# A change to a kernel

A Trainium2 kernel in raw Bass. Each change is traced through the code before it is run; then its result is given, and at the end why.

## The inputs

From the reference program:

~~~python
kernel_name = 'mk_dlrm_tower_d1_rec_r8_4334e6'
~~~

The reference program's inputs, by name, type and shape:

~~~text
dense_ctx: float32 [512, 16]
ids: int32 [512, 27]
tbl_0: float32 [125000, 128]
tbl_1: float32 [12500, 128]
tbl_2: float32 [12500, 128]
tbl_3: float32 [1250, 128]
tbl_4: float32 [12500, 128]
tbl_5: float32 [1000, 128]
tbl_6: float32 [12500, 128]
tbl_7: float32 [1250, 128]
tbl_8: float32 [1250, 128]
tbl_9: float32 [12500, 128]
tbl_10: float32 [1000, 128]
tbl_11: float32 [12500, 128]
tbl_12: float32 [1000, 128]
tbl_13: float32 [1250, 128]
tbl_14: float32 [12500, 128]
tbl_15: float32 [1250, 128]
tbl_16: float32 [1250, 128]
tbl_17: float32 [1250, 128]
tbl_18: float32 [1250, 128]
tbl_19: float32 [12500, 128]
tbl_20: float32 [1250, 128]
tbl_21: float32 [1250, 128]
tbl_22: float32 [1250, 128]
tbl_23: float32 [1000, 128]
tbl_24: float32 [1000, 128]
tbl_25: float32 [1000, 128]
tbl_26: float32 [1250, 128]
W_top1: float32 [367, 512]
b_top1: float32 [512]
W_top2: float32 [512, 256]
b_top2: float32 [256]
W_top3: float32 [256, 1]
~~~

## The kernel

This version passes the check below.

~~~python
import concourse.bass as bass
from concourse import mybir
from contextlib import ExitStack
def dlrm_tower(nc, dense_rows, ids, picked_ids, gathered_tables, picked_tables,
               w1_chunks, b1_cols, w2, b2_cols, w3_cols, out):
    fp32 = mybir.dt.float32
    fp32r = mybir.dt.float32r
    i32 = mybir.dt.int32
    ALU = mybir.AluOpType
    ACT = mybir.ActivationFunctionType
    P = 128
    FG = len(gathered_tables) - LATE
    FP, B = picked_ids.shape
    F = FG + FP
    D = gathered_tables[0].shape[1]
    T = B // P
    S = 2
    G = P // S
    H = 4 // S
    R = P // H
    Q = S * H
    GH = G // H
    QUADS = []
    TILE_QUADS = []
    for t in range(T):
        features = FG + (LATE if t == 0 else 0)
        QUADS += [(t, list(range(f, min(f + 4, features)))) for f in range(0, features, 4)]
        TILE_QUADS.append(len(QUADS))
    NQ = len(QUADS)
    def looked_up(k):
        return slice(P if k >= FP - LATE else 0, B)
    def how_many(k):
        return B - looked_up(k).start
    GB = 16 // S
    GU = 2 * GB
    U = GH // GU
    DN = dense_rows.shape[0]
    NC = len(CHUNKS)
    PAIR_ROWS = [sum(end - first for step, offset, first, end in chunk) for chunk in CHUNKS]
    DENSE_IN = 2
    DH = DN // DENSE_IN
    ROWS = [n + (DH if c < DENSE_IN else 0) for c, n in enumerate(PAIR_ROWS)]
    N1 = w2.shape[0] // P
    N2 = w2.shape[1] // P
    ORDER = [0, 2, 1, 3]
    V = P
    CH = [t.shape[0] // V for t in picked_tables]
    CM = max(CH)
    WARM_UP = 14
    BY_ACT = [2 if chunks == min(CH) and k > 0 else 3 for k, chunks in enumerate(CH)]
    HOT_SPLIT = 3
    TABLES = 3
    RING = 10
    DUE = [1, 2, 3, 4, 5, 6, 7, 8, 9]
    PROGRESS_AT = [0, 0, 0, 0, 1, 2, 3, 4, 5, 7, 8, 9, 10, 12, 13, 14, 15, 16, 17, 18, 20,
                   21, 22, 23, 24, 25, 26, 27, 28, 29, 30, 31, 32, 33, 34, 35, 36, 37, 38, 39, 40,
                   42, 43, 44, 45, 47, 48, 49, 51, 52, 53, 54, 56, 56, 58, 58, 60, 61, 62, 63, 64, 66]
    DURING_PICKS = len(DUE)
    BY_CHUNK = (0, T - 1)
    L1_SIGNALS = [0, N1, N1 + 2, N1 + 4]
    SP_READS = [(0, 1), (0, 1, 2), (0, 1, 2), (0,)]
    ACT_READS = [(2,), (), (), (1,)]
    POOL_READS = (2,)
    ctx = ExitStack()
    with ctx:
        def sb(name, shape, dt=fp32):
            return ctx.enter_context(nc.sbuf_tensor(name, shape, dt))
        def pb(name, shape, dt=fp32):
            return ctx.enter_context(nc.psum_tensor(name, shape, dt))
        def sem(name):
            return ctx.enter_context(nc.semaphore(name))
        ids_sb = sb("ids_sb", [P, T * FG + LATE], i32)
        pick_ids = sb("pick_ids", [V, TABLES, B], i32)
        row_int = sb("row_int", [V, 2, CM], i32)
        row_no = sb("row_no", [V, 2, CM])
        table = sb("table", [V, TABLES, CM, D])
        parts = sb("parts", [V, 2, 2, CM, D], fp32r)
        hot = sb("hot", [V, 2, CM, B], fp32r)
        ident = sb("ident", [P, P])
        rows = sb("rows", [P, RING, 4, D])
        ET = sb("ET", [P, T, G, F, S])
        gram = sb("gram", [P, 2, S, F, GH])
        zT = sb("zT", [P, T, NC, P])
        w1_sb = sb("w1_sb", [P, NC, N1 * P])
        w2_sb = sb("w2_sb", [P, N1, N2 * P])
        w3_sb = sb("w3_sb", [P, N2])
        b1_sb = sb("b1_sb", [P, N1])
        b2_sb = sb("b2_sb", [P, N2])
        h1 = sb("h1", [P, N1, P])
        h2 = sb("h2", [P, N2, P])
        y_sb = table[0:1, 0, 0:B // D, :].rearrange("o a d -> o (a d)")
        psT = pb("psT", [P, 2, 4, P])
        psG = pb("psG", [P, 2, 2, 512])
        psH = pb("psH", [P, 2, 4, P])
        def h1_psum(t, n):
            return psG[:, n // 2, n % 2, 0:P] if t in BY_CHUNK else psH[:, n // 2, n % 2, :]
        def h2_psum(t, n):
            return psH[:, n, 2, :] if t == T - 1 else psH[:, 0, 2 + n, :]
        def y_psum(t):
            return psH[0:1, 0 if t == T - 1 else 1, 3, :]
        def picked_psum(k):
            if k == FP - 2:
                return psH[:, 0, 0:T - 1, :].rearrange("p t s -> p (t s)")
            return psG[:, 0, 0, 0:B - P] if k == FP - 1 else psG[:, k % 2, 0, :]
        psN = psH[:, 1, 0, 0:2 * CM].rearrange("p (x c) -> p x c", x=2)
        grams = nc.dram_tensor("pair_grams", (T, S, G, F * GH), fp32, kind="Internal").ap()
        ids_in = sem("ids_in")
        banks_zero = sem("banks_zero")
        ident_zero = sem("ident_zero")
        ident_ready = sem("ident_ready")
        w1_in = sem("w1_in")
        w2_in = sem("w2_in")
        small_in = sem("small_in")
        dense_in = sem("dense_in")
        gathered = [sem(f"gathered_{n}") for n in range(NQ)]
        pick_ids_in = [sem(f"pick_ids_in_{k}") for k in range(FP)]
        row_int_ready = sem("row_int_ready")
        row_no_ready = sem("row_no_ready")
        table_in = [sem(f"table_in_{k}") for k in range(FP)]
        distance_ready = sem("distance_ready")
        last_hot_ready = sem("last_hot_ready")
        hot_ready = sem("hot_ready")
        high_ready = sem("high_ready")
        first_half_ready = sem("first_half_ready")
        low_ready = sem("low_ready")
        filled = sem("filled")
        picked = sem("picked")
        progress = sem("progress")
        picked_out = sem("picked_out")
        et_dve = sem("et_dve")
        et_act = sem("et_act")
        multiplied = [sem(f"multiplied_{h}") for h in range(H)]
        gram_dve = sem("gram_dve")
        gram_act = sem("gram_act")
        gram_out = [sem(f"gram_out_{t}") for t in range(T)]
        chunk_in = [[sem(f"chunk_in_{t}_{c}") for c in range(NC)] for t in range(T)]
        l1_done = sem("l1_done")
        l2_done = sem("l2_done")
        l3_done = sem("l3_done")
        h1_dve = sem("h1_dve")
        h1_act = sem("h1_act")
        h2_dve = sem("h2_dve")
        h2_act = sem("h2_act")
        y_ready = sem("y_ready")
        out_done = sem("out_done")
        def write_gram(eng, t, s):
            eng.dma_start(grams[t, s, :, :], gram[s:P:S, t % 2, s, :, :].rearrange("q j g -> q (j g)")
                          ).then_inc(gram_out[t], 16)
        def wait_written(eng, t):
            eng.wait_ge(gram_out[t], 16 * S)
        def read_pairs(eng, t, c):
            r = 0
            for step, offset, first, end in CHUNKS[c]:
                n = end - first
                src = grams[t, :, :, :].rearrange("s (h i) x -> (s h) (i x)", h=H)
                src = src[:, 0:step * GH * end].rearrange("q (m k g) -> k m q g", k=step, g=GH)
                eng.dma_start(zT[r:r + n, t, c, :].rearrange("r (q g) -> r q g", q=Q),
                              src[offset, first:end, :, :]).then_inc(chunk_in[t][c], 16)
                r += n
        def row_number(k, c):
            return row_no[:, int(CH[k] != min(CH)), c:c + 1]
        BY_DVE = [n >= DURING_PICKS and n % 2 == 0 for n in range(NQ)]
        def wait_copied(eng, n):
            if sum(BY_DVE[:n]):
                eng.wait_ge(et_dve, sum(BY_DVE[:n]))
            if n - sum(BY_DVE[:n]):
                eng.wait_ge(et_act, n - sum(BY_DVE[:n]))
        def quad_views(n):
            t, fs = QUADS[n]
            return (ET[:, t, :, fs[0]:fs[-1] + 1, :],
                    psT[:, n % 2, 0:len(fs), :].rearrange("d f (s g) -> d g f s", s=S))
        def unit_views(m, bank):
            t, u = divmod(m, U)
            g = GU * u + GB * bank
            return (gram[:, t % 2, :, :, g:g + GB].rearrange("p s j g -> p g j s"),
                    psG[:, m % 2, bank, 0:GB * S * F].rearrange("p (g j s) -> p g j s", j=F, s=S))
        def units(t):
            return [("unit", U * t + u) for u in range(U)]
        def quads(a, b):
            return [("quad", n) for n in range(a, b)]
        def mlp(t):
            return [("layer1", t), ("layer2", t), ("layer2_end", t)]
        steps = units(0) + [("write", 0), ("prepare", FP - 1), ("pick", FP - 2)] + quads(9, 10) + [("pick", FP - 1)]
        steps += quads(10, 12) + [("read", 0)] + units(1) + [("write", 1), ("layer1", 0)] + quads(12, 13)
        steps += [("layer2", 0), ("layer2_end", 0), ("unit", 2 * U), ("layer3", 0), ("unit", 2 * U + 1), ("write", 2)]
        steps += quads(13, 14) + [("layer1", 1)] + quads(14, 16) + [("layer2", 1), ("layer2_end", 1)]
        steps += quads(16, 17) + [("layer3", 1)] + units(3) + [("write", 3)]
        steps += mlp(2) + [("read", T - 1), ("layer3", T - 2), ("chunk", 0), ("chunk", 1), ("chunk", 2),
                           ("relu1", T - 1), ("layer2", T - 1), ("layer3", T - 1)]
        block = ctx.enter_context(nc.Block())
        @block.sync
        def _(sp):
            sp.dma_start(ids_sb[:, :], ids).then_inc(ids_in, 16)
            for k in range(FP):
                if k >= TABLES:
                    sp.wait_ge(hot_ready, 2 * (k - TABLES + 1))
                    sp.wait_ge(last_hot_ready, k - TABLES + 1)
                if k > 0:
                    sp.dma_start(pick_ids[:, k % TABLES, :], picked_ids[k].partition_broadcast(V)
                                 ).then_inc(pick_ids_in[k], 16)
                if k >= TABLES:
                    sp.wait_ge(low_ready, 2 * (k - TABLES + 1))
                sp.dma_start(table[:, k % TABLES, 0:CH[k], :],
                             picked_tables[k].rearrange("(p c) d -> p c d", c=CH[k])).then_inc(table_in[k], 16)
                if k == TABLES - 1:
                    for c in range(DENSE_IN):
                        sp.dma_start(zT[PAIR_ROWS[c]:ROWS[c], :, c, :],
                                     dense_rows[DH * c:DH * (c + 1), :].rearrange("k (t p) -> k t p", p=P)).then_inc(dense_in, 16)
                    sp.dma_start(b1_sb[:, :], b1_cols).then_inc(small_in, 16)
                    sp.dma_start(b2_sb[:, :], b2_cols).then_inc(small_in, 16)
                    sp.dma_start(w3_sb[:, :], w3_cols).then_inc(small_in, 16)
            sp.wait_ge(hot_ready, 2 * (FP - 1))
            sp.dma_start(w1_sb[:, :, :], w1_chunks).then_inc(w1_in, 16)
            for t in range(T):
                sp.wait_ge(gram_dve, U * (t + 1))
                sp.wait_ge(gram_act, U * (t + 1))
                write_gram(sp, t, 0)
                wait_written(sp, t)
                for c in SP_READS[t]:
                    read_pairs(sp, t, c)
                if t == 0:
                    sp.dma_start(w2_sb[:, :, :], w2.rearrange("(k p) n -> p k n", p=P)).then_inc(w2_in, 16)
            sp.wait_ge(y_ready, T)
            sp.dma_start(out.rearrange("b o -> o b"), y_sb[:, :]).then_inc(out_done, 16)
            sp.wait_ge(out_done, 16)
        @block.gpsimd
        def _(pool):
            pool.memset(ident[:, :], 0.0).then_inc(ident_zero, 1)
            pool.wait_ge(ident_zero, 1)
            pool.affine_select(out=ident[:, :], in_=ident[:, :], compare_op=ALU.not_equal, fill=1.0, base=0,
                               pattern=[[-1, P]], channel_multiplier=1).then_inc(ident_ready, 1)
            for x, chunks in enumerate((min(CH), max(CH))):
                pool.iota(row_int[:, x, :], pattern=[[1, CM]], base=0, channel_multiplier=chunks
                          ).then_inc(row_int_ready, 1)
            pool.wait_ge(row_int_ready, 2)
            pool.wait_ge(ids_in, 16)
            number = 0
            for n in range(NQ):
                t, fs = QUADS[n]
                if n >= RING:
                    pool.wait_ge(filled, n - RING + 1)
                for x, f in enumerate(fs):
                    if PROGRESS_AT[number] > 0:
                        pool.wait_ge(progress, PROGRESS_AT[number])
                    pool.indirect_dma_start(
                        out=rows[:, n % RING, x, :], out_offset=None, in_=gathered_tables[f],
                        in_offset=bass.IndirectOffsetOnAxis(ap=ids_sb[:, number:number + 1], axis=0),
                    ).then_inc(gathered[n], 16)
                    number += 1
            wait_written(pool, T - 1)
            for c in POOL_READS:
                read_pairs(pool, T - 1, c)
        @block.tensor
        def _(pe):
            def transposes(n):
                fs = QUADS[n][1]
                pe.wait_ge(gathered[n], 16 * len(fs))
                if n >= 2:
                    wait_copied(pe, n - 1)
                for x, f in enumerate(fs):
                    last = pe.transpose(psT[:, n % 2, x, :], rows[:, n % RING, x, :], ident[:, :])
                last.then_inc(filled, 1)
            def pick(k):
                if k == FP - 1:
                    pe.wait_ge(gram_dve, 1)
                elif k >= 2:
                    pe.wait_ge(picked_out, k - 1)
                for x, ready in enumerate((high_ready, low_ready)):
                    if k == 0 and x == 0:
                        pe.wait_ge(first_half_ready, 1)
                    elif x == 0:
                        pe.wait_ge(ready, k + 1)
                    for c in range(CH[k]):
                        if x == 1 and c in (0, CH[k] // 2):
                            pe.wait_ge(ready, 2 * k + (1 if c == 0 else 2))
                        if k == 0 and x == 0 and c == CH[k] // 2:
                            pe.wait_ge(high_ready, 1)
                        if x == 0:
                            if c in (0, HOT_SPLIT):
                                pe.wait_ge(hot_ready, 2 * k + (1 if c == 0 else 2))
                            elif c == CH[k] - BY_ACT[k]:
                                pe.wait_ge(last_hot_ready, k + 1)
                        last = pe.matmul(picked_psum(k), parts[:, k % 2, x, c, :], hot[:, k % 2, c, looked_up(k)],
                                         start=x == 0 and c == 0, stop=x == 1 and c == CH[k] - 1)
                        if c == CH[k] // 2 - 1 or c == CH[k] - 1 - x:
                            last.then_inc(progress, 1)
                last.then_inc(picked, 1)
            def product_unit(m):
                t, u = divmod(m, U)
                if u == 0:
                    wait_copied(pe, TILE_QUADS[t])
                if m == 0:
                    pe.wait_ge(picked_out, FP - LATE)
                    pe.wait_ge(banks_zero, 1)
                if m == U:
                    pe.wait_ge(picked_out, FP)
                for bank in range(2):
                    if m >= 2:
                        pe.wait_ge(gram_act if bank else gram_dve, m - 1)
                    for x in range(GB):
                        for h in range(H):
                            group = ET[:, t, GH * h + GU * u + GB * bank + x, :, :].rearrange("d f s -> d (f s)")
                            last = pe.matmul(psG[R * h:R * h + S * F, m % 2, bank, S * F * x:S * F * (x + 1)],
                                             group, group, start=True, stop=True)
                            if x == GB - 1:
                                last.then_inc(multiplied[h], 1)
                            if x == GB // 2 - 1 and h == H - 1:
                                last.then_inc(progress, 1)
            def layer1(t):
                for c in range(NC):
                    pe.wait_ge(chunk_in[t][c], 16 * len(CHUNKS[c]))
                if t > 0:
                    pe.wait_ge(y_ready, t)
                for n in range(N1):
                    for c in range(NC):
                        last = pe.matmul(h1_psum(t, n), w1_sb[0:ROWS[c], c, P * n:P * (n + 1)],
                                         zT[0:ROWS[c], t, c, :], start=c == 0, stop=c == NC - 1)
                        if c == 0:
                            last.then_inc(progress, 1)
                    if n % 2 == 1:
                        last.then_inc(l1_done, 1)
            def layer1_chunk(t, c):
                products = U * (T if t == T - 1 else 2)
                if c == 0 and t == 0:
                    pe.wait_ge(w1_in, 16)
                    pe.wait_ge(dense_in, 16 * DENSE_IN)
                pe.wait_ge(chunk_in[t][c], 16 * len(CHUNKS[c]))
                for n in ORDER if c == NC - 1 else range(N1):
                    if c == 0:
                        pe.wait_ge(gram_act if n % 2 else gram_dve, products - 1 + n // 2)
                    last = pe.matmul(h1_psum(t, n), w1_sb[0:ROWS[c], c, P * n:P * (n + 1)],
                                     zT[0:ROWS[c], t, c, :], start=c == 0, stop=c == NC - 1)
                    if c == NC - 1:
                        last.then_inc(l1_done, 1)
                    elif n == N1 - 1:
                        last.then_inc(progress, 1)
            def layer2(t, outputs):
                if t == 0:
                    pe.wait_ge(w2_in, 16)
                if t not in BY_CHUNK:
                    pe.wait_ge(h1_dve, 2 * (t + 1))
                    order = [(k, n) for n in outputs for k in range(N1)]
                else:
                    order = [(k, n) for n in outputs for k in ORDER]
                first, end = order[0][0], order[-1][0]
                for k, n in order:
                    if n == 0:
                        pe.wait_ge(h1_dve if k < 2 else h1_act, 2 * t + 1 + k % 2)
                    last = pe.matmul(h2_psum(t, n), w2_sb[:, k, P * n:P * (n + 1)], h1[:, k, :],
                                     start=k == first, stop=k == end)
                    if k == end:
                        last.then_inc(l2_done, 1)
                    elif k == first:
                        last.then_inc(progress, 1)
            def layer3(t):
                if t == 0:
                    pe.wait_ge(small_in, 48)
                elif t < T - 1:
                    pe.wait_ge(y_ready, t)
                for k in range(N2):
                    if k == 1 and t == T - 1:
                        pe.wait_ge(h2_act, 1)
                    else:
                        pe.wait_ge(h2_dve, N2 * t + k + 1)
                    last = pe.matmul(y_psum(t), w3_sb[:, k:k + 1], h2[:, k, :], start=k == 0, stop=k == N2 - 1)
                last.then_inc(l3_done, 1)
            pe.wait_ge(ident_ready, 1)
            for x in range(WARM_UP):
                pe.matmul(psH[:, 0, 0, :], ident[:, :], ident[:, :], start=True, stop=True)
            for x in range(FP - LATE):
                pick(x)
                for n in range(DURING_PICKS):
                    if DUE[n] == x:
                        transposes(n)
            for step, x in steps:
                if step == "pick":
                    pick(x)
                elif step == "unit":
                    product_unit(x)
                elif step == "quad":
                    transposes(x)
                elif step == "layer1" and x in BY_CHUNK:
                    for c in range(NC):
                        layer1_chunk(x, c)
                elif step == "layer1":
                    layer1(x)
                elif step == "layer2":
                    layer2(x, range(1 if x < T - 1 else N2))
                elif step == "layer2_end":
                    layer2(x, range(1, N2))
                elif step == "layer3":
                    layer3(x)
                elif step == "chunk":
                    layer1_chunk(T - 1, x)
        @block.vector
        def _(dve):
            def quad_copy(n):
                if BY_DVE[n]:
                    dve.wait_ge(filled, n + 1)
                    dve.tensor_copy(*quad_views(n)).then_inc(et_dve, 1)
            def make_hot(k):
                dve.wait_ge(pick_ids_in[k], 16)
                if k >= 2:
                    dve.wait_ge(picked, k - 1)
                own = CH[k] - BY_ACT[k]
                for first, end in ((0, HOT_SPLIT), (HOT_SPLIT, own)):
                    shape = [V, end - first, how_many(k)]
                    numbers = psN[:, int(CH[k] != min(CH)), first:end]
                    dve.tensor_tensor(hot[:, k % 2, first:end, looked_up(k)], pick_ids[:, k % TABLES, looked_up(k)].unsqueeze(1).to_broadcast(shape),
                                      numbers.unsqueeze(2).to_broadcast(shape), ALU.is_equal).then_inc(hot_ready, 1)
            def split_low(k):
                dve.wait_ge(high_ready, k + 1)
                half = CH[k] // 2
                for first, end in ((0, half), (half, CH[k])):
                    dve.tensor_tensor(parts[:, k % 2, 1, first:end, :], table[:, k % TABLES, first:end, :],
                                      parts[:, k % 2, 0, first:end, :], ALU.subtract).then_inc(low_ready, 1)
            def unit_copies(m):
                if m // U >= 2:
                    wait_written(dve, m // U - 2)
                for h in range(H):
                    dve.wait_ge(multiplied[h], 2 * m + 1)
                dve.tensor_copy(*unit_views(m, 0)).then_inc(gram_dve, 1)
            def relu1(t):
                for n in range(2):
                    dve.wait_ge(l1_done, L1_SIGNALS[t] + 1 + (2 * n if t in BY_CHUNK else 0))
                    dve.tensor_scalar(h1[:, n, :], h1_psum(t, n), b1_sb[:, n:n + 1], 0.0, ALU.add, ALU.max
                                      ).then_inc(h1_dve, 1)
            def relu2(t):
                if t < T - 1:
                    dve.wait_ge(l2_done, N2 * (t + 1))
                else:
                    dve.wait_ge(l2_done, N2 * t + 1)
                for n in range(N2 if t < T - 1 else 1):
                    dve.tensor_scalar(h2[:, n, :], h2_psum(t, n), b2_sb[:, n:n + 1], 0.0, ALU.add, ALU.max
                                      ).then_inc(h2_dve, 1)
            def take_y(t):
                dve.wait_ge(l3_done, t + 1)
                dve.tensor_copy(y_sb[:, P * t:P * (t + 1)], y_psum(t)).then_inc(y_ready, 1)
            dve.memset(psG[:, :, 1, :], 0.0).then_inc(banks_zero, 1)
            dve.wait_ge(row_no_ready, 2)
            for k in range(FP - 1):
                make_hot(k)
                split_low(k)
            dve.wait_ge(small_in, 48)
            for step, x in steps:
                if step == "prepare":
                    make_hot(x)
                    split_low(x)
                elif step == "unit":
                    unit_copies(x)
                elif step == "quad":
                    quad_copy(x)
                elif step in ("layer1", "relu1"):
                    relu1(x)
                elif step == "layer2_end" or step == "layer2" and x == T - 1:
                    relu2(x)
                elif step == "layer3":
                    take_y(x)
        @block.scalar
        def _(act):
            def quad_copy(n):
                if not BY_DVE[n]:
                    act.wait_ge(filled, n + 1)
                    act.copy(*quad_views(n)).then_inc(et_act, 1)
            def pick_copy(k):
                act.wait_ge(picked, k + 1)
                tiles = how_many(k) // P
                act.copy(ET[:, T - tiles:T, :, F - 1 - k, :], picked_psum(k).rearrange("d (t s g) -> d t g s", t=tiles, s=S)
                         ).then_inc(picked_out, 1)
            def split_high(k):
                act.wait_ge(table_in[k], 16)
                if k >= 2:
                    act.wait_ge(picked, k - 1)
                half = CH[k] // 2
                if k == 0:
                    act.copy(parts[:, k % 2, 0, 0:half, :], table[:, k % TABLES, 0:half, :]).then_inc(first_half_ready, 1)
                    act.copy(parts[:, k % 2, 0, half:CH[k], :], table[:, k % TABLES, half:CH[k], :]).then_inc(high_ready, 1)
                else:
                    act.copy(parts[:, k % 2, 0, 0:CH[k], :], table[:, k % TABLES, 0:CH[k], :]).then_inc(high_ready, 1)
            def make_last_hot(k, first=0, end=None):
                act.wait_ge(pick_ids_in[k], 16)
                for c in range(CH[k] - BY_ACT[k], CH[k])[first:end]:
                    act.activation(hot[:, k % 2, c, looked_up(k)], pick_ids[:, k % TABLES, looked_up(k)], ACT.Abs, bias=row_number(k, c),
                                   scale=-1.0).then_inc(distance_ready, 1)
            def finish_last_hot(k):
                act.wait_ge(distance_ready, sum(BY_ACT[:k + 1]))
                last = hot[:, k % 2, CH[k] - BY_ACT[k]:CH[k], looked_up(k)]
                act.activation(last, last, ACT.Relu, bias=1.0, scale=-1.0).then_inc(last_hot_ready, 1)
            def unit_copies(m):
                if m // U >= 2:
                    wait_written(act, m // U - 2)
                for h in range(H):
                    act.wait_ge(multiplied[h], 2 * m + 2)
                act.copy(*unit_views(m, 1)).then_inc(gram_act, 1)
            def write_half(t):
                act.wait_ge(gram_dve, U * (t + 1))
                act.wait_ge(gram_act, U * (t + 1))
                write_gram(act, t, 1)
            def read_half(t):
                wait_written(act, t)
                for c in ACT_READS[t]:
                    read_pairs(act, t, c)
            def relu1(t):
                for n in range(2, 4):
                    act.wait_ge(l1_done, L1_SIGNALS[t] + 2 + (2 * (n - 2) if t in BY_CHUNK else 0))
                    act.activation(h1[:, n, :], h1_psum(t, n), ACT.Relu, bias=b1_sb[:, n:n + 1]).then_inc(h1_act, 1)
            def last_relu2():
                act.wait_ge(l2_done, N2 * T)
                act.activation(h2[:, 1, :], h2_psum(T - 1, 1), ACT.Relu, bias=b2_sb[:, 1:2]).then_inc(h2_act, 1)
            act.dma_start(pick_ids[:, 0, :], picked_ids[0].partition_broadcast(V)).then_inc(pick_ids_in[0], 16)
            act.wait_ge(row_int_ready, 2)
            act.copy(row_no[:, :, :], row_int[:, :, :]).then_inc(row_no_ready, 1)
            act.copy(psN, row_int[:, :, :]).then_inc(row_no_ready, 1)
            act.wait_ge(row_no_ready, 2)
            make_last_hot(0, 0, 2)
            split_high(0)
            make_last_hot(0, 2)
            finish_last_hot(0)
            for x in range(FP - LATE):
                split_high(x + 1)
                make_last_hot(x + 1)
                if x + 1 < FP - LATE:
                    finish_last_hot(x + 1)
                pick_copy(x)
                if x + 1 == FP - LATE:
                    finish_last_hot(x + 1)
                for n in range(DURING_PICKS):
                    if DUE[n] == x:
                        quad_copy(n)
            split_high(FP - 1)
            act.wait_ge(small_in, 48)
            for step, x in steps:
                if step == "prepare":
                    make_last_hot(x)
                elif step == "pick":
                    pick_copy(x)
                    if x + 1 < FP:
                        finish_last_hot(x + 1)
                elif step == "unit":
                    unit_copies(x)
                elif step == "quad":
                    quad_copy(x)
                elif step == "write":
                    write_half(x)
                elif step == "read":
                    read_half(x)
                elif step in ("layer1", "relu1"):
                    relu1(x)
                elif step == "layer2" and x == T - 1:
                    last_relu2()
def feature_order(sizes, picked):
    by_size = sorted(range(len(sizes)), key=lambda f: (-sizes[f], f))
    gather, pick = by_size[:-picked], by_size[-picked:]
    return gather, pick[::-1]
def chunk_rows(features, n_dense):
    n = len(features)
    def pair(i, j):
        a, b = sorted((features[i], features[j]))
        return a * n - a * (a + 1) // 2 + b - a - 1
    chunks = [[pair(*divmod(step * m + offset, n)) for step, offset, first, end in chunk for m in range(first, end)]
              for chunk in CHUNKS]
    for c in range(2):
        chunks[c] += [n * (n - 1) // 2 + x for x in range(n_dense // 2 * c, n_dense // 2 * (c + 1))]
    return [c + [-1] * (128 - len(c)) for c in chunks]
PICKED = 12
LATE = 2
CHUNKS = [[(7, 1, 0, 104), (28, 7, 0, 13)], [(7, 2, 0, 104), (28, 7, 13, 26)], [(7, 3, 0, 104), (28, 14, 0, 13)]]
def kernel(**inputs):
    import numpy as np
    import concourse.bacc as bacc
    from concourse.bass_utils import run_bass_kernel_spmd
    def columns(v):
        return np.ascontiguousarray(np.asarray(v).reshape(-1, 128).T)
    ids = np.asarray(inputs["ids"])
    n_dense = inputs["dense_ctx"].shape[1]
    gather, pick = feature_order([inputs[f"tbl_{f}"].shape[0] for f in range(ids.shape[1])], PICKED)
    w1 = np.asarray(inputs["W_top1"])
    w1_chunks = np.zeros((128, len(CHUNKS), w1.shape[1]), w1.dtype)
    for c, chunk in enumerate(chunk_rows(gather + pick[::-1], n_dense)):
        for p, row in enumerate(chunk):
            if row >= 0:
                w1_chunks[p, c] = w1[row]
    gathered = gather + pick[:-1 - LATE:-1]
    arrays = {
        "in_dense": np.ascontiguousarray(np.asarray(inputs["dense_ctx"]).T),
        "in_ids": np.ascontiguousarray(np.concatenate([ids[:128, gathered]] + [ids[b:b + 128, gather] for b in range(128, len(ids), 128)], 1)),
        "in_picked_ids": np.ascontiguousarray(ids[:, pick].T),
        "in_w1": w1_chunks,
        "in_b1": columns(inputs["b_top1"]),
        "in_w2": np.ascontiguousarray(inputs["W_top2"]),
        "in_b2": columns(inputs["b_top2"]),
        "in_w3": columns(inputs["W_top3"]),
    }
    for f in gather + pick:
        table = np.asarray(inputs[f"tbl_{f}"])
        if f in pick:
            table = np.concatenate([table, np.zeros((-len(table) % 128, table.shape[1]), table.dtype)])
        arrays[f"in_tbl_{f}"] = np.ascontiguousarray(table)
    nc = bacc.Bacc("TRN2", target_bir_lowering=False, num_devices=1)
    aps = {name: nc.dram_tensor(name, a.shape, mybir.dt.from_np(a.dtype), kind="ExternalInput").ap()
           for name, a in arrays.items()}
    out = nc.dram_tensor("out_y", (ids.shape[0], 1), mybir.dt.float32, kind="ExternalOutput").ap()
    dlrm_tower(nc, aps["in_dense"], aps["in_ids"], aps["in_picked_ids"],
               [aps[f"in_tbl_{f}"] for f in gathered], [aps[f"in_tbl_{f}"] for f in pick],
               aps["in_w1"], aps["in_b1"], aps["in_w2"], aps["in_b2"], aps["in_w3"], out)
    r = run_bass_kernel_spmd(nc, [arrays], core_ids=[0])
    return r.results[0]["out_y"]
~~~

## The check

Each version is built for the chip and then run in the instruction-level simulator with its race detector on. The run must end, and the outputs must be finite and agree with the reference within bounds. A version can fail by a data race, a semaphore race, a deadlock, NaN or inf, wrong values, a read of memory that it has not written, or a refusal by the build. The simulator fills memory that was never written with NaN and refuses most reads of bytes that still belong to an earlier tile.

## Change 1, to the kernel above

~~~diff
--- before.py
+++ after.py
@@ -2,7 +2,7 @@
 from concourse import mybir
 from contextlib import ExitStack
 def dlrm_tower(nc, dense_rows, ids, picked_ids, gathered_tables, picked_tables,
-               w1_chunks, b1_cols, w2, b2_cols, w3_cols, out):
+               w1_chunks, b1_cols, w2, b2_cols, b2_row, w3_cols, w3_row, out):
     fp32 = mybir.dt.float32
     fp32r = mybir.dt.float32r
     i32 = mybir.dt.int32
@@ -86,18 +86,25 @@
         w3_sb = sb("w3_sb", [P, N2])
         b1_sb = sb("b1_sb", [P, N1])
         b2_sb = sb("b2_sb", [P, N2])
-        h1 = sb("h1", [P, N1, P])
+        h1 = sb("h1", [P, 2, N1, P])
         h2 = sb("h2", [P, N2, P])
-        y_sb = table[0:1, 0, 0:B // D, :].rearrange("o a d -> o (a d)")
+        b2_rows = sb("b2_rows", [P, N2 * P])
+        w3_rows = sb("w3_rows", [P, N2 * P])
+        h2_rows = sb("h2_rows", [P, N2 * P])
+        y_cols = sb("y_cols", [P, T - 1])
+        y_rows = sb("y_rows", [T - 1, P])
+        y_sb = table[0:1, 0, 0, 0:P]
         psT = pb("psT", [P, 2, 4, P])
         psG = pb("psG", [P, 2, 2, 512])
         psH = pb("psH", [P, 2, 4, P])
         def h1_psum(t, n):
             return psG[:, n // 2, n % 2, 0:P] if t in BY_CHUNK else psH[:, n // 2, n % 2, :]
-        def h2_psum(t, n):
-            return psH[:, n, 2, :] if t == T - 1 else psH[:, 0, 2 + n, :]
-        def y_psum(t):
-            return psH[0:1, 0 if t == T - 1 else 1, 3, :]
+        def h2_rows_psum(t):
+            return (psT[:, t % 2, 0:2, :] if t else psH[:, 0, 2:4, :]).rearrange("p n s -> p (n s)")
+        def last_h2_psum(n):
+            return psH[:, n, 2, :]
+        y_psum = psH[0:1, 0, 3, :]
+        y_rows_psum = psT[0:T - 1, 1, 0, :]
         def picked_psum(k):
             if k == FP - 2:
                 return psH[:, 0, 0:T - 1, :].rearrange("p t s -> p (t s)")
@@ -139,6 +146,10 @@
         l3_done = sem("l3_done")
         h1_dve = sem("h1_dve")
         h1_act = sem("h1_act")
+        rows_added = sem("rows_added")
+        y_cols_ready = sem("y_cols_ready")
+        y_turned = sem("y_turned")
+        y_rows_ready = sem("y_rows_ready")
         h2_dve = sem("h2_dve")
         h2_act = sem("h2_act")
         y_ready = sem("y_ready")
@@ -169,24 +180,22 @@
             t, fs = QUADS[n]
             return (ET[:, t, :, fs[0]:fs[-1] + 1, :],
                     psT[:, n % 2, 0:len(fs), :].rearrange("d f (s g) -> d g f s", s=S))
-        def unit_views(m, bank):
+        def copied_by_dve(t):
+            return U * (t + 1) + (1 if t == T - 1 else 0)
+        def unit_views(m, bank, first=0, end=GB):
             t, u = divmod(m, U)
             g = GU * u + GB * bank
-            return (gram[:, t % 2, :, :, g:g + GB].rearrange("p s j g -> p g j s"),
-                    psG[:, m % 2, bank, 0:GB * S * F].rearrange("p (g j s) -> p g j s", j=F, s=S))
+            return (gram[:, t % 2, :, :, g + first:g + end].rearrange("p s j g -> p g j s"),
+                    psG[:, m % 2, bank, S * F * first:S * F * end].rearrange("p (g j s) -> p g j s", j=F, s=S))
         def units(t):
             return [("unit", U * t + u) for u in range(U)]
         def quads(a, b):
             return [("quad", n) for n in range(a, b)]
-        def mlp(t):
-            return [("layer1", t), ("layer2", t), ("layer2_end", t)]
         steps = units(0) + [("write", 0), ("prepare", FP - 1), ("pick", FP - 2)] + quads(9, 10) + [("pick", FP - 1)]
         steps += quads(10, 12) + [("read", 0)] + units(1) + [("write", 1), ("layer1", 0)] + quads(12, 13)
-        steps += [("layer2", 0), ("layer2_end", 0), ("unit", 2 * U), ("layer3", 0), ("unit", 2 * U + 1), ("write", 2)]
-        steps += quads(13, 14) + [("layer1", 1)] + quads(14, 16) + [("layer2", 1), ("layer2_end", 1)]
-        steps += quads(16, 17) + [("layer3", 1)] + units(3) + [("write", 3)]
-        steps += mlp(2) + [("read", T - 1), ("layer3", T - 2), ("chunk", 0), ("chunk", 1), ("chunk", 2),
-                           ("relu1", T - 1), ("layer2", T - 1), ("layer3", T - 1)]
+        steps += [("layer2", 0)] + units(2) + [("write", 2)] + quads(13, 14) + [("layer1", 1)] + quads(14, 17)
+        steps += units(3) + [("write", 3), ("layer1", 2), ("layer2", 1), ("layer2", 2), ("read", T - 1), ("turn", 0)]
+        steps += [("chunk", 0), ("chunk", 1), ("chunk", 2), ("relu1", T - 1), ("last_layer2", 0), ("last_layer3", 0)]
         block = ctx.enter_context(nc.Block())
         @block.sync
         def _(sp):
@@ -209,10 +218,12 @@
                     sp.dma_start(b1_sb[:, :], b1_cols).then_inc(small_in, 16)
                     sp.dma_start(b2_sb[:, :], b2_cols).then_inc(small_in, 16)
                     sp.dma_start(w3_sb[:, :], w3_cols).then_inc(small_in, 16)
+                    sp.dma_start(b2_rows[:, :], b2_row.partition_broadcast(P)).then_inc(small_in, 16)
+                    sp.dma_start(w3_rows[:, :], w3_row.partition_broadcast(P)).then_inc(small_in, 16)
             sp.wait_ge(hot_ready, 2 * (FP - 1))
             sp.dma_start(w1_sb[:, :, :], w1_chunks).then_inc(w1_in, 16)
             for t in range(T):
-                sp.wait_ge(gram_dve, U * (t + 1))
+                sp.wait_ge(gram_dve, copied_by_dve(t))
                 sp.wait_ge(gram_act, U * (t + 1))
                 write_gram(sp, t, 0)
                 wait_written(sp, t)
@@ -220,9 +231,11 @@
                     read_pairs(sp, t, c)
                 if t == 0:
                     sp.dma_start(w2_sb[:, :, :], w2.rearrange("(k p) n -> p k n", p=P)).then_inc(w2_in, 16)
-            sp.wait_ge(y_ready, T)
-            sp.dma_start(out.rearrange("b o -> o b"), y_sb[:, :]).then_inc(out_done, 16)
-            sp.wait_ge(out_done, 16)
+            sp.wait_ge(y_rows_ready, 1)
+            sp.dma_start(out[0:B - P, :].rearrange("(t p) o -> t (p o)", p=P), y_rows[:, :]).then_inc(out_done, 16)
+            sp.wait_ge(y_ready, 1)
+            sp.dma_start(out[B - P:B, :].rearrange("p o -> o p"), y_sb).then_inc(out_done, 16)
+            sp.wait_ge(out_done, 32)
         @block.gpsimd
         def _(pool):
             pool.memset(ident[:, :], 0.0).then_inc(ident_zero, 1)
@@ -309,8 +322,11 @@
             def layer1(t):
                 for c in range(NC):
                     pe.wait_ge(chunk_in[t][c], 16 * len(CHUNKS[c]))
-                if t > 0:
-                    pe.wait_ge(y_ready, t)
+                if t == 1:
+                    pe.wait_ge(rows_added, 1)
+                if t == 2:
+                    pe.wait_ge(h1_dve, 4)
+                    pe.wait_ge(h1_act, 4)
                 for n in range(N1):
                     for c in range(NC):
                         last = pe.matmul(h1_psum(t, n), w1_sb[0:ROWS[c], c, P * n:P * (n + 1)],
@@ -328,42 +344,42 @@
                 for n in ORDER if c == NC - 1 else range(N1):
                     if c == 0:
                         pe.wait_ge(gram_act if n % 2 else gram_dve, products - 1 + n // 2)
+                        if t == T - 1 and n == N1 - 1:
+                            pe.wait_ge(gram_dve, copied_by_dve(t))
                     last = pe.matmul(h1_psum(t, n), w1_sb[0:ROWS[c], c, P * n:P * (n + 1)],
                                      zT[0:ROWS[c], t, c, :], start=c == 0, stop=c == NC - 1)
                     if c == NC - 1:
                         last.then_inc(l1_done, 1)
                     elif n == N1 - 1:
                         last.then_inc(progress, 1)
-            def layer2(t, outputs):
+            def layer2_rows(t):
                 if t == 0:
                     pe.wait_ge(w2_in, 16)
-                if t not in BY_CHUNK:
-                    pe.wait_ge(h1_dve, 2 * (t + 1))
-                    order = [(k, n) for n in outputs for k in range(N1)]
-                else:
-                    order = [(k, n) for n in outputs for k in ORDER]
-                first, end = order[0][0], order[-1][0]
-                for k, n in order:
-                    if n == 0:
-                        pe.wait_ge(h1_dve if k < 2 else h1_act, 2 * t + 1 + k % 2)
-                    last = pe.matmul(h2_psum(t, n), w2_sb[:, k, P * n:P * (n + 1)], h1[:, k, :],
-                                     start=k == first, stop=k == end)
-                    if k == end:
+                pe.wait_ge(h1_dve, 2 * (t + 1))
+                for k in range(N1):
+                    if k >= 2:
+                        pe.wait_ge(h1_act, 2 * t + 1 + k % 2)
+                    last = pe.matmul(h2_rows_psum(t), h1[:, t % 2, k, :], w2_sb[:, k, :], start=k == 0, stop=k == N1 - 1)
+                    if k == N1 - 1:
                         last.then_inc(l2_done, 1)
-                    elif k == first:
+                    elif k != 1:
                         last.then_inc(progress, 1)
-            def layer3(t):
-                if t == 0:
-                    pe.wait_ge(small_in, 48)
-                elif t < T - 1:
-                    pe.wait_ge(y_ready, t)
+            def last_layer2():
+                for n in range(N2):
+                    for k in ORDER:
+                        if n == 0:
+                            pe.wait_ge(h1_dve if k < 2 else h1_act, 2 * (T - 1) + 1 + k % 2)
+                        last = pe.matmul(last_h2_psum(n), w2_sb[:, k, P * n:P * (n + 1)], h1[:, (T - 1) % 2, k, :],
+                                         start=k == ORDER[0], stop=k == ORDER[-1])
+                    last.then_inc(l2_done, 1)
+            def last_layer3():
                 for k in range(N2):
-                    if k == 1 and t == T - 1:
-                        pe.wait_ge(h2_act, 1)
-                    else:
-                        pe.wait_ge(h2_dve, N2 * t + k + 1)
-                    last = pe.matmul(y_psum(t), w3_sb[:, k:k + 1], h2[:, k, :], start=k == 0, stop=k == N2 - 1)
+                    pe.wait_ge(h2_act if k else h2_dve, 1)
+                    last = pe.matmul(y_psum, w3_sb[:, k:k + 1], h2[:, k, :], start=k == 0, stop=k == N2 - 1)
                 last.then_inc(l3_done, 1)
+            def turn_y():
+                pe.wait_ge(y_cols_ready, T - 1)
+                pe.transpose(y_rows_psum, y_cols[:, :], ident[:, :]).then_inc(y_turned, 1)
             pe.wait_ge(ident_ready, 1)
             for x in range(WARM_UP):
                 pe.matmul(psH[:, 0, 0, :], ident[:, :], ident[:, :], start=True, stop=True)
@@ -385,11 +401,14 @@
                 elif step == "layer1":
                     layer1(x)
                 elif step == "layer2":
-                    layer2(x, range(1 if x < T - 1 else N2))
-                elif step == "layer2_end":
-                    layer2(x, range(1, N2))
-                elif step == "layer3":
-                    layer3(x)
+                    layer2_rows(x)
+                elif step == "turn":
+                    turn_y()
+                elif step == "last_layer2":
+                    last_layer2()
+                elif step == "last_layer3":
+                    pe.wait_ge(small_in, 80)
+                    last_layer3()
                 elif step == "chunk":
                     layer1_chunk(T - 1, x)
         @block.vector
@@ -420,28 +439,36 @@
                 for h in range(H):
                     dve.wait_ge(multiplied[h], 2 * m + 1)
                 dve.tensor_copy(*unit_views(m, 0)).then_inc(gram_dve, 1)
+                if m == U * T - 1:
+                    for h in range(H):
+                        dve.wait_ge(multiplied[h], 2 * m + 2)
+                    dve.tensor_copy(*unit_views(m, 1, GB // 2)).then_inc(gram_dve, 1)
             def relu1(t):
                 for n in range(2):
                     dve.wait_ge(l1_done, L1_SIGNALS[t] + 1 + (2 * n if t in BY_CHUNK else 0))
-                    dve.tensor_scalar(h1[:, n, :], h1_psum(t, n), b1_sb[:, n:n + 1], 0.0, ALU.add, ALU.max
+                    dve.tensor_scalar(h1[:, t % 2, n, :], h1_psum(t, n), b1_sb[:, n:n + 1], 0.0, ALU.add, ALU.max
                                       ).then_inc(h1_dve, 1)
-            def relu2(t):
-                if t < T - 1:
-                    dve.wait_ge(l2_done, N2 * (t + 1))
-                else:
-                    dve.wait_ge(l2_done, N2 * t + 1)
-                for n in range(N2 if t < T - 1 else 1):
-                    dve.tensor_scalar(h2[:, n, :], h2_psum(t, n), b2_sb[:, n:n + 1], 0.0, ALU.add, ALU.max
-                                      ).then_inc(h2_dve, 1)
-            def take_y(t):
-                dve.wait_ge(l3_done, t + 1)
-                dve.tensor_copy(y_sb[:, P * t:P * (t + 1)], y_psum(t)).then_inc(y_ready, 1)
+            def finish_rows(t):
+                dve.wait_ge(l2_done, t + 1)
+                dve.tensor_tensor(h2_rows[:, :], h2_rows_psum(t), b2_rows[:, :], ALU.add).then_inc(rows_added, 1)
+                dve.wait_ge(rows_added, t + 1)
+                dve.scalar_tensor_tensor(h2_rows[:, :], h2_rows[:, :], 0.0, w3_rows[:, :], ALU.max, ALU.mult,
+                                         accum_out=y_cols[:, t:t + 1]).then_inc(y_cols_ready, 1)
+            def take_rows():
+                dve.wait_ge(y_turned, 1)
+                dve.tensor_copy(y_rows[:, :], y_rows_psum).then_inc(y_rows_ready, 1)
+            def last_relu2():
+                dve.wait_ge(l2_done, T)
+                dve.tensor_scalar(h2[:, 0, :], last_h2_psum(0), b2_sb[:, 0:1], 0.0, ALU.add, ALU.max).then_inc(h2_dve, 1)
+            def take_y():
+                dve.wait_ge(l3_done, 1)
+                dve.tensor_copy(y_sb, y_psum).then_inc(y_ready, 1)
             dve.memset(psG[:, :, 1, :], 0.0).then_inc(banks_zero, 1)
             dve.wait_ge(row_no_ready, 2)
             for k in range(FP - 1):
                 make_hot(k)
                 split_low(k)
-            dve.wait_ge(small_in, 48)
+            dve.wait_ge(small_in, 80)
             for step, x in steps:
                 if step == "prepare":
                     make_hot(x)
@@ -452,10 +479,14 @@
                     quad_copy(x)
                 elif step in ("layer1", "relu1"):
                     relu1(x)
-                elif step == "layer2_end" or step == "layer2" and x == T - 1:
-                    relu2(x)
-                elif step == "layer3":
-                    take_y(x)
+                elif step == "layer2":
+                    finish_rows(x)
+                elif step == "turn":
+                    take_rows()
+                elif step == "last_layer2":
+                    last_relu2()
+                elif step == "last_layer3":
+                    take_y()
         @block.scalar
         def _(act):
             def quad_copy(n):
@@ -491,9 +522,9 @@
                     wait_written(act, m // U - 2)
                 for h in range(H):
                     act.wait_ge(multiplied[h], 2 * m + 2)
-                act.copy(*unit_views(m, 1)).then_inc(gram_act, 1)
+                act.copy(*unit_views(m, 1, 0, GB // 2 if m == U * T - 1 else GB)).then_inc(gram_act, 1)
             def write_half(t):
-                act.wait_ge(gram_dve, U * (t + 1))
+                act.wait_ge(gram_dve, copied_by_dve(t))
                 act.wait_ge(gram_act, U * (t + 1))
                 write_gram(act, t, 1)
             def read_half(t):
@@ -503,10 +534,10 @@
             def relu1(t):
                 for n in range(2, 4):
                     act.wait_ge(l1_done, L1_SIGNALS[t] + 2 + (2 * (n - 2) if t in BY_CHUNK else 0))
-                    act.activation(h1[:, n, :], h1_psum(t, n), ACT.Relu, bias=b1_sb[:, n:n + 1]).then_inc(h1_act, 1)
+                    act.activation(h1[:, t % 2, n, :], h1_psum(t, n), ACT.Relu, bias=b1_sb[:, n:n + 1]).then_inc(h1_act, 1)
             def last_relu2():
-                act.wait_ge(l2_done, N2 * T)
-                act.activation(h2[:, 1, :], h2_psum(T - 1, 1), ACT.Relu, bias=b2_sb[:, 1:2]).then_inc(h2_act, 1)
+                act.wait_ge(l2_done, T + 1)
+                act.activation(h2[:, 1, :], last_h2_psum(1), ACT.Relu, bias=b2_sb[:, 1:2]).then_inc(h2_act, 1)
             act.dma_start(pick_ids[:, 0, :], picked_ids[0].partition_broadcast(V)).then_inc(pick_ids_in[0], 16)
             act.wait_ge(row_int_ready, 2)
             act.copy(row_no[:, :, :], row_int[:, :, :]).then_inc(row_no_ready, 1)
@@ -528,7 +559,7 @@
                     if DUE[n] == x:
                         quad_copy(n)
             split_high(FP - 1)
-            act.wait_ge(small_in, 48)
+            act.wait_ge(small_in, 80)
             for step, x in steps:
                 if step == "prepare":
                     make_last_hot(x)
@@ -546,7 +577,7 @@
                     read_half(x)
                 elif step in ("layer1", "relu1"):
                     relu1(x)
-                elif step == "layer2" and x == T - 1:
+                elif step == "last_layer2":
                     last_relu2()
 def feature_order(sizes, picked):
     by_size = sorted(range(len(sizes)), key=lambda f: (-sizes[f], f))
@@ -589,7 +620,9 @@
         "in_b1": columns(inputs["b_top1"]),
         "in_w2": np.ascontiguousarray(inputs["W_top2"]),
         "in_b2": columns(inputs["b_top2"]),
+        "in_b2_row": np.ascontiguousarray(np.asarray(inputs["b_top2"]).reshape(-1)),
         "in_w3": columns(inputs["W_top3"]),
+        "in_w3_row": np.ascontiguousarray(np.asarray(inputs["W_top3"]).reshape(-1)),
     }
     for f in gather + pick:
         table = np.asarray(inputs[f"tbl_{f}"])
@@ -602,6 +635,6 @@
     out = nc.dram_tensor("out_y", (ids.shape[0], 1), mybir.dt.float32, kind="ExternalOutput").ap()
     dlrm_tower(nc, aps["in_dense"], aps["in_ids"], aps["in_picked_ids"],
                [aps[f"in_tbl_{f}"] for f in gathered], [aps[f"in_tbl_{f}"] for f in pick],
-               aps["in_w1"], aps["in_b1"], aps["in_w2"], aps["in_b2"], aps["in_w3"], out)
+               aps["in_w1"], aps["in_b1"], aps["in_w2"], aps["in_b2"], aps["in_b2_row"], aps["in_w3"], aps["in_w3_row"], out)
     r = run_bass_kernel_spmd(nc, [arrays], core_ids=[0])
     return r.results[0]["out_y"]
~~~

### Trace

1. Hunks in order.
 - Signature: adds `b2_row`, `w3_row`.
 - Buffers: `h1` gets a parity axis. `b2_rows`, `w3_rows`, `h2_rows`, `y_cols`, `y_rows` are new. `y_sb` shrinks to [1,128]. `h2_rows_psum` uses psH bank 0 (t=0), psT bank 1 (t=1), psT bank 0 (t=2).
 - Semaphores: `rows_added`, `y_cols_ready`, `y_turned`, `y_rows_ready`.
 - `copied_by_dve`, `unit_views` with `first`, `end`: the last unit's bank 1 is split.
 - `steps`: reordered, with new `turn`, `last_layer2`, `last_layer3`.
 - SP: two more `small_in` loads, `copied_by_dve(t)` wait, two output DMAs.
 - PE: `layer1` waits, `layer1_chunk` wait, `layer2_rows`, `last_layer2`, `last_layer3`, `turn_y`.
 - DVE: extra copy in `unit_copies`, `finish_rows`, `take_rows`, `last_relu2`, `take_y`.
 - ACT: halved last copy, `write_half` wait, `h1` parity, `last_relu2` threshold.
 - Host: the two row arrays.

2. Shapes. `PROGRESS_AT` has 62 entries and CHUNKS covers 3·104+39 = 351 = 27·26/2 pairs, so F=27, FG=15, T=4, and gathers = 17+45 = 62. Quads are 5+4+4+4 = 17. S=2, H=2, GB=8, U=2, N1=4, N2=2. A unit bank holds 8·54 = 432 columns.

3. Does the removed layer 2 starve `progress`? Each pick gives 4 increments (48 in all), each unit 2. Before quad 13: 48+12 (units 0 to 5)+2 (`layer1_chunk` 0)+2 (`layer2_rows(0)`, k=0 and 2) = 64. Quad 13 needs up to 53. `layer1(1)` adds 4, giving 68, and the last gather in quad 16 needs 66. The counts suffice.

4. Removed waits: does `layer1(1)` still avoid its readers? It writes psH[:,0,0:2], the bank that `finish_rows(0)` reads. `pe.wait_ge(rows_added, 1)` follows that read. `layer1(2)` overwrites what relu1(1) reads; `h1_dve` 4 and `h1_act` 4 are exactly the totals after tiles 0 and 1. Both are covered.

5. Units(2) reuse psG, which held `h1_psum(0, n)`. `layer2_rows(0)` waits `h1_dve` 2 and `h1_act` 1 then 2, so every relu1(0) read ends before PE reaches m=4.

6. `h1` parity: tile 2 rewrites slot 0. relu1(2) waits `l1_done` 7 (DVE) or 8 (ACT), which PE raises after `layer2_rows(0)`; the Trainium skill says matmuls complete in program order. Tile 3 rewrites slot 1 after `layer2_rows(1)` in the same way.

7. psT as row output: m=6 runs `wait_copied(pe, 17)`, so all quad copies are done before `layer2_rows(1)` writes bank 1. `layer2_rows(2)` writes bank 0 while DVE may read bank 1. `turn_y` writes bank 1 after `y_cols_ready` 3, hence after `finish_rows(1)` has read it.

8. Values: `lhsT=h1[:, t % 2, k, :]` is [K, samples] and `w2_sb[:, k, :]` is [K, 256], giving [128, 256] in one bank. The bias varies along columns, matching `b2_rows`. max 0, times w3, summed over 256 columns fits the old layer 3, if `accum_out` sums; the skill does not say how it combines. One PSUM input in `tensor_tensor` is legal. The transpose of [128,3] gives [3,128], stored as (t p).

9. `h2_rows` between `finish_rows(1)` and `finish_rows(2)`: the second `tensor_tensor` rewrites bytes that the previous `scalar_tensor_tensor` reads and writes, behind only `dve.wait_ge(l2_done, t + 1)`, which does not depend on it. The in-instruction RAW has the `rows_added` wait. The WAW/WAR rests on one engine's order; the skill calls VectorE's queue strict FIFO and shows stale data only for read-after-write. Left as a minor doubt.

10. Last tile. `last_layer2` writes psH bank 0 after `h1_dve` 7, then bank 1 after `h1_act` 8. `l2_done` is 3 after the rows, then 4 and 5, matching T and T+1. DVE reads bank 0 while PE writes bank 1. `y_psum` in bank 0 is written after `h2_dve` 1. `y_sb` in `table` slot 0 is long dead. Five `small_in` loads make 80; two output DMAs make 32. No cycle appears in the step orders: DVE and PE both go layer1(2), layer2(1), layer2(2), turn.

11. Split copy at m=7, where m%2=1. ACT waits `multiplied[h]` ≥ 16 for both h, then runs `act.copy(*unit_views(m, 1, 0, 4))`, reading `psG[:, 1, 1, 0:216]`. DVE copies bank 0 after 15, then runs
`dve.wait_ge(multiplied[h], 2 * m + 2)` and `dve.tensor_copy(*unit_views(m, 1, GB // 2))`, reading `psG[:, 1, 1, 216:432]`.
Question: does anything order these two reads? Both wait on the same PE value 16. ACT does not wait on `gram_dve` before its copy, and DVE does not wait on `gram_act`. Bank 0 copying on DVE (432 elements) starts at 15, and ACT starts at 16, so overlap of the two bank-1 reads is open.

12. Does sharing the bank matter for two reads? `psG[:, 1, 1, :]` is 512 fp32 = 2 KiB = one bank, and both views span all 128 partitions. The Trainium skill's PSUM page states that a ScalarE read and a VectorE read in the same bank and quadrant collide even at disjoint columns, with wrong data read. Elsewhere the code keeps engines apart: unit bank 0 to DVE and bank 1 to ACT, relu1 halves in separate banks, quads one bank per copy. This pair is the first to share a bank with nothing that orders the two. The destination `gram` bytes are disjoint in g, so only the bank itself is at issue.

13. Does the new PE wait close it? `pe.wait_ge(gram_dve, copied_by_dve(t))` = 9 before n=3 protects PE's rewrite of that bank from the DVE read. It does not order DVE against ACT. The SP and `write_half` waits come after both copies as well.

14. SBUF grows by about 5 KiB per partition (`h1` +2, three rows of 1 KiB, small rest). No total is formed here.

15. Weighing: counts, parity, row layout and the end sequence close. The unordered ACT/DVE reads of bank `psG[:, 1, 1]` at m=7 are a same-bank, same-quadrant access by two engines, present on every run. The h2_rows reuse is weaker and of the same class. Whether the detector counts two reads as a bank conflict is the main uncertainty. The forecast is a data race in the form of a PSUM bank conflict.

Verdict before the run: it fails with a data race (chance of passing: 42 in 100).

### Result

The version failed with a data race.

~~~text
PsumBankConflict: PSUM bank conflict (core 0): DVE READ(psG) and the earlier Activation READ(psG) both use PSUM bank 5, partitions 0-31, and nothing orders them: the earlier instruction is Activation instruction #101 and engine DVE is only synchronized with Activation instructions through #99.
Prior Instruction I-1592 : ACT TensorCopy wait:S[multiplied_1]>=16 out=[dt.float32@gram_set+1752:[[3456, 128], [1, 4], [32, 27], [864, 2]]] in=[dt.float32@psG_set+1536:[[2048, 128], [1, 216]]]  update:S[gram_act]++1
Current Instruction I-1361 : DVE TensorCopy wait:S[multiplied_1]>=16 out=[dt.float32@gram_set+1756:[[3456, 128], [1, 4], [32, 27], [864, 2]]] in=[dt.float32@psG_set+1752:[[2048, 128], [1, 216]]]  update:S[gram_dve]++1
~~~

## Trying a fix

Steps 11 and 12 found it. ACT #101, I-1592, reads columns from 1536 and DVE I-1361 from 1752, both in bank 5 after `multiplied_1` reaches 16. DVE needs an ACT completion wait: `gram_act` at 8, which is `m + 1`. No other split bank was found.

~~~diff
--- before.py
+++ after.py
@@ -443,4 +443,5 @@
                     for h in range(H):
                         dve.wait_ge(multiplied[h], 2 * m + 2)
+                    dve.wait_ge(gram_act, m + 1)
                     dve.tensor_copy(*unit_views(m, 1, GB // 2)).then_inc(gram_dve, 1)
             def relu1(t):
~~~

The eighth `gram_act` increment comes with ACT's half copy at m=7, so DVE's half follows that read. ACT's copy waits for `gram_out[1]` and the products, never for DVE's second half, so no cycle forms; later counts stay 8 and 9. The remaining risk lies in code not yet reached, `h2_rows` reused by `finish_rows(2)` on engine order alone and the final transpose, and in `accum_out` summing, whose values are not yet compared. These lower the odds moderately. Chance of passing: 83 in 100.

The patched version failed with a data race.

~~~text
RaceCondition: Single-core race (core 0)
WRITE(h2_rows) without proper synchronization with prior op WRITE(h2_rows) which is DVE instruction #72, but this WRITE is only synchronized with DVE instructions through #71.
Prior Instruction I-1370 : DVE TensorScalarPtr wait:S[rows_added]>=2 out=[dt.float32@h2_rows_set:[[256, 128], [1, 256]], dt.float32@y_cols_set+1:[[3, 128], [1, 1]]] in=[dt.float32@h2_rows_set:[[256, 128], [1, 256]], 0, dt.float32@w3_rows_set:[[256, 128], [1, 256]]] op0=AluOpType.max reverse0=False op1=AluOpType.mult reverse1=False apply_transpose=False is_tensor_scalar_addr=False is_scalar_tensor_tensor=True is_tensor_tensor_scan=False negate_second_output=False  update:S[y_cols_ready]++1
[cut]
~~~

### A second try, on top of the first

The bank conflict no longer shows, and a second fault that it hid appears. DVE #72, I-1370, waits `rows_added` at 2, so it is the `scalar_tensor_tensor` of `finish_rows(1)`. The current instruction is cut off; it is likely the `tensor_tensor` of `finish_rows(2)`, which rewrites `h2_rows`. Its `l2_done` wait at 3 follows PE work that waits for nothing of #72, so DVE is known only through #71, the count that the wait on `rows_added` at 2 gives. The change's single `h2_rows` buffer and adjacent row steps set this off; step 9 left it as a doubt. The repair must wait for the previous row's completion: `y_cols_ready` at `t`, which #72 raises from 1 to 2. Placed before the addition in `finish_rows`, it covers both reuses without another buffer. `y_cols` columns are disjoint, and the other rewritten buffers have such waits.

~~~diff
--- before.py
+++ after.py
@@ -451,4 +451,6 @@
                                       ).then_inc(h1_dve, 1)
             def finish_rows(t):
+                if t > 0:
+                    dve.wait_ge(y_cols_ready, t)
                 dve.wait_ge(l2_done, t + 1)
                 dve.tensor_tensor(h2_rows[:, :], h2_rows_psum(t), b2_rows[:, :], ALU.add).then_inc(rows_added, 1)
~~~

Before rows 1 and 2 are added, DVE now waits for 1 and 2 increments of `y_cols_ready`, both from earlier DVE instructions, so the rewrite is ordered and no cycle can form. The next increment follows each wait, and PE still waits for 3. What remains untested is the transpose, `accum_out` summing, the two output stores and the values; `h1` parity and the last tile recount cleanly. Chance of passing: 87 in 100.

The patched version passed the check.

The run confirms both waits together: the ACT and DVE reads of the last unit's second bank are ordered, and so is the reuse of `h2_rows`. The current instruction in the second message was a guess, not shown by it. The patch cures both faults, but gives up the overlap of the two half copies; at `t` = 1 the new `y_cols_ready` wait looks redundant, since the chain through `h1_dve` at 4 already covers it. The patched version was not run on a chip.

## Why change 1 failed

The Trainium skill's PSUM page decides the first fault: ScalarE and VectorE accesses to one bank and quadrant must be ordered, reads of disjoint columns included. Before the change DVE copied only bank 0 of a unit and ACT only bank 1.

The second fault's rule, as the check applies it: on VectorE, rewriting bytes that an earlier instruction of the same engine writes needs a wait that implies its completion, or an explicit drain. Before the change such a chain guarded `h2`: for tiles 1 and 2 PE waited for `y_ready` before `layer1`, whose results led to that tile's `relu2`, and for the last tile PE's `layer3(T - 2)` had waited for `h2_dve`.

A chip would be harmed where the two reads overlap: that page measures ScalarE-read against VectorE-read raising `PSUM_COLLISION`, mostly with wrong data (this kernel on a chip: not run). Harm on a chip from the second fault is not shown here; what is shown is the check's refusal.

The trace in hindsight. The forecast was right, by the right cause. Steps 11 and 12 decided it, and step 13 rightly saw that the PE wait orders only PE's rewrite.

The recount agrees: `gram_dve` 9, `progress` 64 before quad 13, `l2_done` 3, 4, 5.

The result settles the doubt in step 15: the checker does count two reads as a conflict. The doubt in step 9 was a second fault, hidden by the first: the first try's run failed on the reuse of `h2_rows`, so resting it on one engine's order was not enough for the check. Step 8's summing by `accum_out` was a guess, borne out when the patched version passed with the values in bounds.

To carry over. When a PSUM evacuation is split between ScalarE and VectorE, compare the banks of the two views and not their columns: two reads of one bank and quadrant need an order between the engines or separate banks. When one engine reuses a scratch buffer, look for a completion wait that covers its own last write.
